# A change to a kernel

A Trainium2 kernel in raw Bass for eight cores. Each change is traced through the code before it is run; then its result is given, and at the end why.

## The inputs

From the reference program:

~~~python
kernel_name = 'mk_seq_preln_d1_jaxref_1024_bda8b1'
def setup_inputs(seed: int = 0):
    np.random.seed(seed)
    _w = jnp.asarray
    def _L0_attn_setup():
        import jax, jax.numpy as jnp
        import numpy as np
        N_HEADS = 1
        LATENT_DIM = 1024
        SCALE = 1.0 / float(np.sqrt(LATENT_DIM * N_HEADS))
        key = jax.random.key(seed)
        kx, kq, ko = jax.random.split(key, 3)
        B, S, D = (4, 4096, 1024)
        x = jax.random.normal(kx, (B, S, D), dtype=jnp.float32)
        w_qkv = jax.random.normal(kq, (3 * N_HEADS * (LATENT_DIM // N_HEADS), D), dtype=jnp.float32) * 0.02
        w_o = jax.random.normal(ko, (LATENT_DIM, N_HEADS * (LATENT_DIM // N_HEADS)), dtype=jnp.float32) * 0.02
        return {'x': x, 'w_qkv': w_qkv, 'w_o': w_o}
    _L0_attn_in = _L0_attn_setup()
    def _L0_ffn_setup():
        import jax, jax.numpy as jnp
        import numpy as np
        EPS = 1e-06
        LN_EPS = 1e-05
        def _absmean_core(W):
            gamma = jnp.mean(jnp.abs(W)) + EPS
            Ws = W / gamma
            Wq = jnp.sign(Ws) * jnp.minimum(jnp.round(jnp.abs(Ws)), 1.0)
            return (Wq, gamma)
        @jax.custom_vjp
        def absmean(W):
            return _absmean_core(W)[0]
        def _absmean_fwd(W):
            Wq, gamma = _absmean_core(W)
            return (Wq, gamma)
        def _absmean_bwd(gamma, g):
            return (g / gamma,)
        absmean.defvjp(_absmean_fwd, _absmean_bwd)
        def layernorm(x, w, b, eps=LN_EPS):
            mu = jnp.mean(x, axis=-1, keepdims=True)
            var = jnp.mean((x - mu) ** 2, axis=-1, keepdims=True)
            return (x - mu) * jax.lax.rsqrt(var + eps) * w + b
        key = jax.random.key(seed)
        k1, k2, k3 = jax.random.split(key, 3)
        d, h = (1024, 4096)
        B, T = (8, 2048)
        return {'x': jax.random.normal(k1, (B, T, d), jnp.float32), 'W_fc': jax.random.normal(k2, (h, d), jnp.float32), 'ln_w': jnp.ones((h,), jnp.float32), 'ln_b': jnp.zeros((h,), jnp.float32), 'W_proj': jax.random.normal(k3, (d, h), jnp.float32)}
    _L0_ffn_in = _L0_ffn_setup()
    _d = {
        "L0_attn_x": _L0_attn_in["x"],
        "L0_attn_w_qkv": _L0_attn_in["w_qkv"],
        "L0_attn_w_o": _L0_attn_in["w_o"],
        "L0_ffn_W_fc": _L0_ffn_in["W_fc"],
        "L0_ffn_ln_w": _L0_ffn_in["ln_w"],
        "L0_ffn_ln_b": _L0_ffn_in["ln_b"],
        "L0_ffn_W_proj": _L0_ffn_in["W_proj"],
    }
    _x0 = _d["L0_attn_x"]
    _d["L0_attn_x"] = jax.random.normal(jax.random.fold_in(jax.random.key(seed), 1), (16, 2048, 1024), dtype=_x0.dtype)
    del _x0
    return _d
~~~

## The kernel

This version passes the check below. Parts that the changes do not touch are left out, as marked.

~~~python
import numpy as np
import concourse.bass as bass
import concourse.mybir as mybir
from concourse.bass_utils import run_bass_kernel_spmd
from contextlib import ExitStack
F32 = mybir.dt.float32
I32 = mybir.dt.int32
BF16 = mybir.dt.bfloat16
F16 = mybir.dt.float16
F8 = mybir.dt.float8e4
AX = mybir.AxisListType.X
OP = mybir.AluOpType
AF = mybir.ActivationFunctionType
NCORES = 8
NT = 4096
D = 1024
H = 4096
NB = 8
NJ = 32
EPS = 1e-5
QEPS = 1e-6
INV_H = 1.0 / 4096.0
INV_W = 1.0 / float(D * H)
LSCALE = 1024.0
XO = list(range(4, 16)) + list(range(4))
SCAN0, SCAN1 = 1, 26
def scan_tiles(j):
    if not SCAN0 <= j < SCAN1:
        return []
    n = SCAN1 - SCAN0
    return list(range(32 * (j - SCAN0) // n, 32 * (j - SCAN0 + 1) // n))
def scan_on_act(t):
    return t % 2 == 1
J_GP = 27
J_QP = 29
N_QP0 = NJ - J_QP
LA = 4
K_V = 11
K_ABS = 6
def build_nc():
    nc = bass.Bass("TRN2", target_bir_lowering=False)
    dx = nc.dram_tensor("x", [NT, D], F32, kind="ExternalInput").ap()
    dwv = nc.dram_tensor("wv", [D, D], F32, kind="ExternalInput").ap()
    dwo = nc.dram_tensor("wo", [D, D], F32, kind="ExternalInput").ap()
    dwf = nc.dram_tensor("wf", [16, 128, 2048], F32, kind="ExternalInput").ap()
    dwp = nc.dram_tensor("wp", [H, D], F32, kind="ExternalInput").ap()
    dlnw = nc.dram_tensor("lnw", [128, 32], F32, kind="ExternalInput").ap()
    dlnb = nc.dram_tensor("lnb", [128, 32], F32, kind="ExternalInput").ap()
    dident = nc.dram_tensor("ident", [128, 128], F32, kind="ExternalInput").ap()
    dout = nc.dram_tensor("out", [NT, D], F32, kind="ExternalOutput").ap()
    xg = dx.rearrange("(g p) d -> g p d", p=128)
    og = dout.rearrange("(g p) d -> g p d", p=128)
    wvg = dwv.rearrange("(c p) d -> c p d", p=128)
# ... lines 54 to 56 left out
    ps = lambda n, w: es.enter_context(nc.psum_tensor(n, [128, w], F32))
    sem = lambda n: es.enter_context(nc.semaphore(n))
    top = [(nc.sbuf_base + 31) // 32 * 32]
    def at(n, shape, dt, offset):
        return nc.alloc_sbuf_tensor_at(n, shape, dt, offset=offset)
    def new(n, shape, dt, nbytes):
        o = top[0]
        top[0] += (nbytes + 31) // 32 * 32
        return at(n, shape, dt, o)
    with es:
        big = top[0]
        top[0] += 131072
        WF = at("WF", [128, NJ, D], F32, big)
        WO1 = at("WO1", [128, 4, D], F32, big + 114688)
        G = at("G", [128, NJ, 2, 512], F16, big)
        QP = at("QP", [128, NJ, D], F8, big + 65536)
        hi32 = big + 98304
        U = at("U", [128, D], F32, hi32)
        AV = [at(f"AV{k}", [128, D], F32, hi32 + 4096 * (1 + k)) for k in range(2)]
        ATT1 = at("ATT1", [128, D], F32, hi32 + 12288)
        XE = [at(f"XE{k}", [128, D], F32, hi32 + 16384 + 4096 * k) for k in range(2)]
        HLm = [at(f"HL{k}", [128, 2, D], F16, hi32 + 24576 + 4096 * k) for k in range(2)]
        wv_at = top[0]
        QF = new("QF", [128, NJ, D], F8, 32768)
        WV = at("WV", [128, 8, D], F32, wv_at)
        wo_at = top[0]
        LT = new("LT", [128, 2, 8, 512], F16, 16384)
        WO0 = at("WO0", [128, 4, D], F32, wo_at)
        XR = [new(f"XR{k}", [128, D], F32, 4096) for k in range(4)]
        ATT0 = new("ATT0", [128, D], F32, 4096)
        s_at = top[0]
        S1 = new("S1", [128, 512], F32, 2048)
        S2 = new("S2", [128, 512], F32, 2048)
        gt_at = top[0]
        GT = [new(f"GT{k}", [128, 512], F32, 2048) for k in range(2)]
        i16_at = top[0]
        GSQ = new("GSQ", [128, 512], F32, 2048)
# ... lines 94 to 96 left out
        HL = lambda gr: (HL0 if gr < 4 else HLm)[gr % 2]
        ATT = [ATT0, ATT1]
        lnw = new("lnw_c", [128, 32], F32, 128)
        lnb = new("lnb_c", [128, 32], F32, 128)
        LW = new("LW", [128, NJ, 6], BF16, 384)
# ... lines 102 to 104 left out
        def cols(n):
            a = _c[0]
            _c[0] += n
            return small[:, a:a + n]
        one = cols(1); selu = cols(1); selv = cols(1)
        mx = cols(1); icc = cols(1); cc = cols(1)
        bnp = cols(24); mv1 = cols(8); mv2 = cols(8)
# ... lines 112 to 114 left out
        pscan = cols(32)
        gsum = cols(1); tf = cols(1); tp = cols(1)
        m3 = cols(4); t3 = cols(4); rc3 = cols(4); r3 = cols(4); r3c = cols(4); nmr = cols(4)
        FB = ps("FB", 2048)
        PB = ps("PB", 2048)
        F = [FB[:, 512 * k:512 * k + 512] for k in range(4)]
        P = [PB[:, 1024 * k:1024 * k + 1024] for k in range(2)]
        d_cfg = sem("d_cfg")
        d_ring = [sem(f"d_ring{k}") for k in range(4)]
        d_wv = [sem(f"d_wv{k}") for k in range(4)]
        d_wo = [sem(f"d_wo{k}") for k in range(4)]
        d_wf = [sem(f"d_wf{k}") for k in range(16)]
# ... lines 127 to 132 left out
        v_gf = sem("v_gf"); v_tf = sem("v_tf"); v_qf = sem("v_qf")
        v_scp = sem("v_scp"); v_gp = sem("v_gp"); v_tp = sem("v_tp"); v_qp = sem("v_qp")
# ... lines 135 to 139 left out
        a_scf = sem("a_scf"); a_sf = sem("a_sf"); a_scp = sem("a_scp"); a_sp = sem("a_sp")
        a_gelu = sem("a_gelu"); a_sq = sem("a_sq")
        a_r4 = sem("a_r4"); a_l4 = sem("a_l4")
        a_ev = sem("a_ev")
        g_s1 = sem("g_s1"); g_s2 = sem("g_s2")
# ... lines 145 to 147 left out
        ring = []
# ... lines 149 to 154 left out
        at_ring = {what: 80 + m for m, what in enumerate(ring)}
        def landed(r):
            return d_ring[r % 4], 16 * (r // 4 + 1)
        def released(m):
            what, n = ring[m]
            if what == "ln2":
                return v_lo, n + 1
            if what == "att":
                return v_acc, n + 1
            return v_wa, 16 + n + 1
        block = es.enter_context(nc.Block())
        @block.sync
        def _(sync):
            sync.dma_start(out=ident[:], in_=dident[:]).then_inc(d_cfg, 16)
            sync.dma_start(out=lnw[:], in_=dlnw[:]).then_inc(d_cfg, 16)
            sync.dma_start(out=lnb[:], in_=dlnb[:]).then_inc(d_cfg, 16)
            for n in range(16):
                if n >= 4:
                    sync.wait_ge(p_sv, n - 3)
                sync.dma_start(out=XR[n % 4][:], in_=xg[XO[n], :, :]).then_inc(d_ring[n % 4], 16)
            for k in range(4):
                WO, h = (WO0, k) if k < 2 else (WO1, k - 2)
                sync.dma_start(out=WO[:, 2 * h:2 * h + 2, :],
                               in_=wog[2 * k:2 * k + 2].rearrange("c p d -> p c d")).then_inc(d_wo[k], 16)
            for k in range(16):
                if k >= 14:
                    sync.wait_ge(v_wa, 2 * (k - 14) + 14)
                sync.dma_start(out=WF[:, 2 * k:2 * k + 2, :],
                               in_=dwf[k].rearrange("p (j d) -> p j d", j=2)).then_inc(d_wf[k], 16)
            def transposes(gr):
                sync.wait_ge(v_lo, gr + 1)
                for s in range(2):
                    sync.dma_start_transpose(out=LT[:, s, :, 128 * (gr % 4):128 * (gr % 4) + 128],
                                             in_=HL(gr)[:, s, :]).then_inc(d_tr[gr % 2], 16)
            def scanned(q):
                sync.wait_ge(a_scp if scan_on_act(q) else v_scp, q // 2 + 1)
            for t in range(32):
                if t < 4:
                    sync.wait_ge(v_lo, t + 1)
                else:
                    scanned(t - 4)
                r = 16 + t
                sync.dma_start(out=XR[r % 4][:], in_=wpg[t, :, :]).then_inc(d_ring[r % 4], 16)
            for u in range(32):
                if u < 4:
                    scanned(28 + u)
                else:
                    sync.wait_ge(v_qp, u - 3)
                r = 48 + u
                sync.dma_start(out=XR[r % 4][:], in_=wpg[u, :, :]).then_inc(d_ring[r % 4], 16)
            def load(m):
                if m < 4:
                    sync.wait_ge(v_qp, 29 + m)
                else:
                    s, v = released(m - 4)
                    sync.wait_ge(s, v)
                what, n = ring[m]
                if what == "ln2":
                    src = xg[n, :, :]
                elif what == "att":
                    src = xg[16 + n, :, :]
                else:
                    src = wvg[n, :, :] if n < 8 else wog[n - 8, :, :]
                r = 80 + m
                sync.dma_start(out=XR[r % 4][:], in_=src).then_inc(d_ring[r % 4], 16)
            m = 0
            for b in range(1, NB):
# ... lines 222 to 232 left out
        def _(gpsimd):
            for j in range(NJ):
                gpsimd.wait_ge(a_gelu, j + 1)
                if j == 0:
                    gpsimd.tensor_copy(out=S1[:], in_=GT[j % 2][:]).then_inc(g_s1, 1)
                else:
                    gpsimd.wait_ge(g_s1, j)
                    gpsimd.tensor_tensor(out=S1[:], in0=S1[:], in1=GT[j % 2][:], op=OP.add).then_inc(g_s1, 1)
                gpsimd.wait_ge(a_sq, j + 1)
                if j == 0:
                    gpsimd.tensor_copy(out=S2[:], in_=GSQ[:]).then_inc(g_s2, 1)
                else:
                    gpsimd.wait_ge(g_s2, j)
                    gpsimd.tensor_tensor(out=S2[:], in0=S2[:], in1=GSQ[:], op=OP.add).then_inc(g_s2, 1)
            gpsimd.wait_ge(v_qf, 32)
            for gr in range(2):
                gpsimd.dma_start(out=XE[gr][:], in_=xg[gr, :, :]).then_inc(d_xe[gr], 16)
            for gr in range(31):
                if gr < 3:
                    gpsimd.wait_ge(v_rest, gr + 1)
                else:
                    gpsimd.wait_ge(v_pf, gr + 1)
                gpsimd.dma_start(out=og[gr, :, :], in_=XE[gr % 2][:]).then_inc(d_out[gr % 2], 16)
                if gr + 2 < 32:
                    gpsimd.wait_ge(d_out[gr % 2], 16 * (gr // 2 + 1))
                    gpsimd.dma_start(out=XE[gr % 2][:], in_=xg[gr + 2, :, :]).then_inc(d_xe[gr % 2], 16)
            for hh in range(2):
                gpsimd.wait_ge(v_pf, 32 + hh)
                gpsimd.dma_start(out=og[31, :, 512 * hh:512 * hh + 512],
                                 in_=XE[1][:, 512 * hh:512 * hh + 512]).then_inc(d_out[1], 16)
            gpsimd.wait_ge(d_out[0], 16 * 16)
            gpsimd.wait_ge(d_out[1], 16 * 17)
        @block.scalar
        def _(scalar):
            def sign_f(j):
                if j == 0:
                    scalar.wait_ge(v_tf, 1)
                scalar.activation(out=QF[:, j, :], in_=WF[:, j, :], func=AF.Sign, saturate=False,
                                  bias=tf).then_inc(a_sf, 1)
            def sign_p(u):
                s, v = landed(48 + u)
                scalar.wait_ge(s, v)
                if u == 0:
                    scalar.wait_ge(v_tp, 1)
                scalar.activation(out=QP[:, u, :], in_=XR[(48 + u) % 4][:], func=AF.Sign, saturate=False,
                                  bias=tp).then_inc(a_sp, 1)
            def ln2(b):
                scalar.wait_ge(v_rc2, b + 1)
                scalar.activation(out=r2, in_=rc2, func=AF.Sqrt, scale=LSCALE * LSCALE).then_inc(a_r2, 1)
                for g in range(4):
                    gr = 4 * b + g
                    r = at_ring[("ln2", gr)]
                    scalar.wait_ge(v_l, gr + 1)
                    if gr >= 6:
                        scalar.wait_ge(d_tr[gr % 2], 32 * (gr // 2 - 2))
                    scalar.activation(out=HL(gr)[:, 0, :], in_=XR[r % 4][:], func=AF.Copy).then_inc(a_hi, 1)
            def stats(b):
                scalar.wait_ge(v_rc3, b + 1)
                scalar.activation(out=r3, in_=rc3, func=AF.Sqrt).then_inc(a_r3, 1)
            def abs_f(k):
                scalar.wait_ge(d_wf[k], 16)
                for j in range(2 * k, 2 * k + 2):
                    if j % 2 == 0 and k >= K_V:
                        continue
                    n = j if k < K_V else K_V + k
                    if n >= 2:
                        scalar.wait_ge(a_scf, n - 1)
                    scalar.activation(out=P[n % 2], in_=WF[:, j, :], func=AF.Abs,
                                      accum_out=pscan[:, j:j + 1]).then_inc(a_scf, 1)
            def hi_0(g):
                scalar.wait_ge(v_l, g + 1)
                if g >= 2:
                    scalar.wait_ge(p_tr, 4 * (g - 2) + 4)
                scalar.activation(out=HL(g)[:, 0, :], in_=XR[XO.index(g) % 4][:], func=AF.Copy).then_inc(a_hi, 1)
            def evict_hi(g):
                for h in range(2):
                    u = 4 * g + h
                    scalar.wait_ge(p_tr, u + 1)
                    scalar.activation(out=LT[:, 0, 4 * h:4 * h + 4, 128 * g:128 * g + 128],
                                      in_=F[u % 3].rearrange("p (c t) -> p c t", t=128),
                                      func=AF.Copy).then_inc(a_ev, 1)
            scalar.preload_act_table(AF.Sqrt)
            for q in range(8):
                k = 2 * (q % 2)
                scalar.wait_ge(v_rc1, q + 1)
                scalar.activation(out=r1[:, k:k + 2], in_=rc1[:, k:k + 2], func=AF.Sqrt).then_inc(a_r1, 1)
                if 2 <= q < 6:
                    scalar.dma_start(out=WV[:, 2 * (q - 2):2 * (q - 2) + 2, :],
                                     in_=wvg[2 * (q - 2):2 * (q - 2) + 2].rearrange("c p d -> p c d")
                                     ).then_inc(d_wv[q - 2], 16)
# ... lines 323 to 339 left out
            for b in range(NB):
                for j in range(NJ):
                    c = NJ * b + j
                    if b == 0 and j + LA < NJ:
                        sign_f(j + LA)
                    scalar.wait_ge(p_fc, c + 1)
                    if c >= 2:
                        scalar.wait_ge(v_g, c - 1)
                        if c < 34:
                            scalar.wait_ge(g_s1, min(c - 1, 32))
                    scalar.activation(out=GT[c % 2][:], in_=F[j % 4], func=AF.Gelu,
                                      scale=1.0 / LSCALE).then_inc(a_gelu, 1)
                    if 1 <= c <= NJ:
                        scalar.wait_ge(g_s2, c)
                    elif c > NJ:
                        scalar.wait_ge(v_s2, c - NJ)
                    scalar.wait_ge(a_gelu, c + 1)
                    scalar.activation(out=GSQ[:], in_=GT[c % 2][:], func=AF.Square).then_inc(a_sq, 1)
                    if b == 0:
                        for t in scan_tiles(j):
                            if not scan_on_act(t):
                                continue
                            s, v = landed(16 + t)
                            scalar.wait_ge(s, v)
                            k = t // 2
                            if k >= 2:
                                scalar.wait_ge(a_scp, k - 1)
                            scalar.activation(out=P[k % 2], in_=XR[(16 + t) % 4][:], func=AF.Abs,
                                              accum_out=pscan[:, t:t + 1]).then_inc(a_scp, 1)
                        if j >= J_QP:
                            if j == J_QP:
                                scalar.wait_ge(v_qf, 24)
                            sign_p(j - J_QP)
                if b == 0:
# ... lines 374 to 396 left out
        def _(tensor):
            def spread(col, out, signal):
                last = None
                for c in range(8):
                    last = tensor.matmul(out=out[:, 128 * c:128 * c + 128],
                                         lhsT=col[:, c:c + 1].to_broadcast([128, 128]),
                                         rhs=ident[:], start=True, stop=True, skip_group_check=True)
                last.then_inc(signal, 1)
            def sums(b):
                last = None
                for q in range(4):
                    for k, S in enumerate((S1, S2)):
                        last = tensor.matmul(out=F[2][:, 2 * q + k:2 * q + k + 1],
                                             lhsT=S[:, 128 * q:128 * q + 128], rhs=one,
                                             start=True, stop=True, skip_group_check=True)
                last.then_inc(p_stat, 1)
# ... lines 413 to 417 left out
            for n in range(16):
# ... lines 419 to 422 left out
                for hh in range(2):
                    tensor.matmul(out=F[hh], lhsT=rb, rhs=XR[n % 4][:, 512 * hh:512 * hh + 512],
                                  start=(n == 0), stop=(n == 15), skip_group_check=True)
                tensor.matmul(out=F[2][:, 0:2], lhsT=rb, rhs=mv1[:, 2 * m:2 * m + 2],
                              start=(n == 0), stop=(n == 15), skip_group_check=True).then_inc(p_sv, 1)
            tensor.wait_ge(v_v, 1)
            spread(vcol, FB[:, 0:1024], p_vb)
# ... lines 430 to 456 left out
            for b in range(NB):
# ... lines 458 to 488 left out
                if b == 0:
                    O = [P[0], P[1], FB[:, 0:1024]]
                    tensor.wait_ge(v_tp, 1)
                    for j in range(NJ):
# ... lines 493 to 507 left out
                        if j == 0:
                            tensor.wait_ge(g_s1, NJ)
                            tensor.wait_ge(g_s2, NJ)
# ... lines 511 to 575 left out
        def _(vector):
            def group_stats(tile, out):
                vector.bn_stats(out=bnp[:, 0:6], in_=tile[:, 0:512])
                vector.bn_stats(out=bnp[:, 6:12], in_=tile[:, 512:1024])
                vector.drain()
                vector.bn_aggr(out=out, in_=bnp[:, 0:12])
            def split3(src, dst):
                vector.tensor_copy(out=dst(0), in_=src)
                vector.drain()
                vector.tensor_tensor(out=split[:], in0=src, in1=dst(0), op=OP.subtract)
                vector.drain()
                vector.tensor_copy(out=dst(1), in_=split[:])
                vector.drain()
                vector.tensor_tensor(out=dst(2), in0=split[:], in1=dst(1), op=OP.subtract)
            def attend(tile, row, col, c):
                return vector.scalar_tensor_tensor(out=tile, in0=tile, scalar=1.0, in1=row,
                                                   op0=OP.mult, op1=OP.mult, accum_out=col[:, c:c + 1])
            def ln2_l(b):
                for g in range(4):
                    gr = 4 * b + g
                    r = XO.index(gr) if b == 0 else at_ring[("ln2", gr)]
                    s, v = landed(r)
                    vector.wait_ge(s, v)
                    vector.tensor_tensor(out=XR[r % 4][:], in0=XR[r % 4][:], in1=ATT[b // 4][:], op=OP.add)
                    vector.drain()
                    group_stats(XR[r % 4], mv2[:, 2 * g:2 * g + 2])
                vector.drain()
                mean = mv2.rearrange("p (g k) -> p g k", k=2)[:, :, 0]
                var = mv2.rearrange("p (g k) -> p g k", k=2)[:, :, 1]
                vector.tensor_scalar(out=ve, in0=var, scalar1=EPS, scalar2=None, op0=OP.add)
                vector.drain()
                vector.reciprocal(out=rc2, in_=ve).then_inc(v_rc2, 1)
                vector.wait_ge(a_r2, b + 1)
                vector.scalar_tensor_tensor(out=nb2, in0=mean, scalar=-1.0, in1=r2, op0=OP.mult, op1=OP.mult)
                vector.drain()
                for g in range(4):
                    gr = 4 * b + g
                    r = XO.index(gr) if b == 0 else at_ring[("ln2", gr)]
                    vector.tensor_scalar(out=XR[r % 4][:], in0=XR[r % 4][:], scalar1=r2[:, g:g + 1],
                                         scalar2=nb2[:, g:g + 1], op0=OP.mult, op1=OP.add).then_inc(v_l, 1)
            def ln2_lo(gr):
                r = XO.index(gr) if gr < 4 else at_ring[("ln2", gr)]
                vector.wait_ge(v_l, gr + 1)
                vector.wait_ge(a_hi, gr + 1)
                vector.tensor_tensor(out=HL(gr)[:, 1, :], in0=XR[r % 4][:], in1=HL(gr)[:, 0, :],
                                     op=OP.subtract).then_inc(v_lo, 1)
            def ln2(b):
                ln2_l(b)
                for g in range(4):
                    ln2_lo(4 * b + g)
            def evict_lo(g):
                for h in range(2):
                    u = 4 * g + 2 + h
                    vector.wait_ge(p_tr, u + 1)
                    vector.tensor_copy(out=LT[:, 1, 4 * h:4 * h + 4, 128 * g:128 * g + 128],
                                       in_=F[u % 3].rearrange("p (c t) -> p c t", t=128)).then_inc(v_ev, 1)
            def quant_f(j):
                vector.wait_ge(a_sf, j + 1)
                vector.scalar_tensor_tensor(out=QF[:, j, :], in0=WF[:, j, :], scalar=tf, in1=QF[:, j, :],
                                            op0=OP.is_gt, op1=OP.min, saturate=False).then_inc(v_qf, 1)
            def quant_p(u):
                vector.wait_ge(a_sp, u + 1)
                vector.scalar_tensor_tensor(out=QP[:, u, :], in0=XR[(48 + u) % 4][:], scalar=tp, in1=QP[:, u, :],
                                            op0=OP.is_gt, op1=OP.min, saturate=False).then_inc(v_qp, 1)
            def threshold(src, out):
                vector.tensor_scalar(out=out, in0=src, scalar1=INV_W, scalar2=QEPS, op0=OP.mult, op1=OP.add)
                vector.drain()
                return vector.tensor_scalar(out=out, in0=out, scalar1=0.5, scalar2=None, op0=OP.mult)
# ... lines 644 to 661 left out
            def first(gr, ps):
                xe = XE[gr % 2]
                vector.wait_ge(d_xe[gr % 2], 16 * (gr // 2 + 1))
                vector.wait_ge(p_proj, gr + 1)
                vector.scalar_tensor_tensor(out=xe[:], in0=ps, scalar=r3c[:, gr:gr + 1], in1=xe[:],
                                            op0=OP.mult, op1=OP.add).then_inc(v_pf, 1)
            def rest(gr):
                xe = XE[gr % 2]
                vector.drain()
                vector.scalar_tensor_tensor(out=xe[:], in0=U[:], scalar=nmr[:, gr:gr + 1], in1=xe[:],
                                            op0=OP.mult, op1=OP.add)
                vector.drain()
                vector.tensor_tensor(out=xe[:], in0=xe[:], in1=AV[0][:], op=OP.add).then_inc(v_rest, 1)
# ... lines 675 to 743 left out
            for q in range(8):
                m = 2 * (q % 2)
                for i in range(2):
                    n = 2 * q + i
                    s, v = landed(n)
                    vector.wait_ge(s, v)
                    vector.bn_stats(out=bnp[:, 12 * i:12 * i + 6], in_=XR[n % 4][:, 0:512])
                    vector.bn_stats(out=bnp[:, 12 * i + 6:12 * i + 12], in_=XR[n % 4][:, 512:1024])
                vector.drain()
                if q >= 2:
                    vector.wait_ge(p_sv, 2 * q - 2)
                for i in range(2):
                    vector.bn_aggr(out=mv1[:, 2 * (m + i):2 * (m + i) + 2], in_=bnp[:, 12 * i:12 * i + 12])
# ... lines 757 to 771 left out
            for c in range(8):
                vector.wait_ge(d_wo[c // 2], 16)
                attend((WO0 if c < 4 else WO1)[:, c % 4, :], FB[:, 0:1024], acol, c).then_inc(v_wa, 1)
            vector.drain().then_inc(v_a, 1)
            vector.wait_ge(p_ab, 1)
# ... lines 777 to 787 left out
            for k in range(K_V, 16):
                vector.wait_ge(d_wf[k], 16)
                vector.tensor_reduce(out=pscan[:, 2 * k:2 * k + 1], in_=WF[:, 2 * k, :], axis=AX, op=OP.add,
                                     apply_absolute_value=True)
            vector.wait_ge(a_scf, 16 + K_V)
            vector.drain()
            vector.reduce_sum(out=gsum, in_=pscan, axis=AX).then_inc(v_gf, 1)
            vector.wait_ge(p_gf, 1)
            threshold(F[3][:, 0:1], tf).then_inc(v_tf, 1)
            for j in range(LA):
                quant_f(j)
            for b in range(NB):
                for j in range(NJ):
# ... lines 801 to 805 left out
                    if b == 0 and j + LA < NJ:
                        quant_f(j + LA)
                    if b >= 1:
                        vector.wait_ge(a_sq, c + 1)
                        if j == 0:
                            vector.wait_ge(p_stat, b)
                            vector.tensor_copy(out=S1[:], in_=g[:])
                            vector.tensor_copy(out=S2[:], in_=GSQ[:]).then_inc(v_s2, 1)
                        else:
                            vector.tensor_tensor(out=S1[:], in0=S1[:], in1=g[:], op=OP.add)
                            vector.tensor_tensor(out=S2[:], in0=S2[:], in1=GSQ[:], op=OP.add).then_inc(v_s2, 1)
# ... lines 817 to 819 left out
                    if b == 0:
                        for t in scan_tiles(j):
                            if scan_on_act(t):
                                continue
                            s, v = landed(16 + t)
                            vector.wait_ge(s, v)
                            vector.tensor_reduce(out=pscan[:, t:t + 1], in_=XR[(16 + t) % 4][:], axis=AX, op=OP.add,
                                                 apply_absolute_value=True).then_inc(v_scp, 1)
                        if j == SCAN1 - 1:
                            vector.wait_ge(a_scp, 16)
                            vector.drain()
                            vector.reduce_sum(out=gsum, in_=pscan, axis=AX).then_inc(v_gp, 1)
                        if j == J_GP:
                            vector.wait_ge(p_gp, 1)
                            threshold(PB[:, 2044:2045], tp).then_inc(v_tp, 1)
                        if j >= J_QP:
                            quant_p(j - J_QP)
# ... lines 837 to 893 left out
_NC_CACHE = None
def kernel(L0_attn_x, L0_attn_w_qkv, L0_attn_w_o, L0_ffn_W_fc, L0_ffn_ln_w,
# ... lines 896 to 906 left out
    if _NC_CACHE is None:
        _NC_CACHE = build_nc()
# ... lines 909 to 920 left out
~~~

## The check

Each version is built for the chip and then run in the instruction-level simulator with its race detector on. The run must end, and the outputs must be finite and agree with the reference within bounds. A version can fail by a data race, a semaphore race, a deadlock, NaN or inf, wrong values, a read of memory that it has not written, or a refusal by the build. The simulator fills memory that was never written with NaN and refuses most reads of bytes that still belong to an earlier tile.

## Change 1, to the kernel above

~~~diff
--- before.py
+++ after.py
@@ -24,19 +24,17 @@
 LSCALE = 1024.0
 XO = list(range(4, 16)) + list(range(4))
 SCAN0, SCAN1 = 1, 26
-def scan_tiles(j):
+def scan_pairs(j):
     if not SCAN0 <= j < SCAN1:
         return []
     n = SCAN1 - SCAN0
-    return list(range(32 * (j - SCAN0) // n, 32 * (j - SCAN0 + 1) // n))
-def scan_on_act(t):
-    return t % 2 == 1
+    return list(range(16 * (j - SCAN0) // n, 16 * (j - SCAN0 + 1) // n))
 J_GP = 27
 J_QP = 29
 N_QP0 = NJ - J_QP
 LA = 4
-K_V = 11
-K_ABS = 6
+K_V = (0, 8, 10, 12, 14)
+K_ABS = 8
 def build_nc():
     nc = bass.Bass("TRN2", target_bir_lowering=False)
     dx = nc.dram_tensor("x", [NT, D], F32, kind="ExternalInput").ap()
@@ -79,10 +77,14 @@
         wv_at = top[0]
         QF = new("QF", [128, NJ, D], F8, 32768)
         WV = at("WV", [128, 8, D], F32, wv_at)
-        wo_at = top[0]
+        lt_at = top[0]
         LT = new("LT", [128, 2, 8, 512], F16, 16384)
-        WO0 = at("WO0", [128, 4, D], F32, wo_at)
-        XR = [new(f"XR{k}", [128, D], F32, 4096) for k in range(4)]
+        WO0 = at("WO0", [128, 4, D], F32, lt_at)
+        XRT = new("XR", [128, 4, D], F32, 16384)
+        XR = [XRT[:, k, :] for k in range(4)]
+        XR2 = [XRT[:, 2 * k:2 * k + 2, :].rearrange("p k d -> p (k d)") for k in range(2)]
+        XS = [at(f"XS{n}", [128, D], F32, wv_at + 4096 * n) for n in range(8)]
+        XS += [at(f"XS{8 + n}", [128, D], F32, lt_at + 4096 * n) for n in range(4)] + XR
         ATT0 = new("ATT0", [128, D], F32, 4096)
         s_at = top[0]
         S1 = new("S1", [128, 512], F32, 2048)
@@ -121,6 +123,7 @@
         P = [PB[:, 1024 * k:1024 * k + 1024] for k in range(2)]
         d_cfg = sem("d_cfg")
         d_ring = [sem(f"d_ring{k}") for k in range(4)]
+        d_x = [sem(f"d_x{k}") for k in range(12)]
         d_wv = [sem(f"d_wv{k}") for k in range(4)]
         d_wo = [sem(f"d_wo{k}") for k in range(4)]
         d_wf = [sem(f"d_wf{k}") for k in range(16)]
@@ -131,7 +134,7 @@
         v_rc1 = sem("v_rc1"); v_v = sem("v_v"); v_a = sem("v_a"); v_wa = sem("v_wa"); v_att = sem("v_att")
         v_rc2 = sem("v_rc2"); v_l = sem("v_l"); v_lo = sem("v_lo")
         v_gf = sem("v_gf"); v_tf = sem("v_tf"); v_qf = sem("v_qf")
-        v_scp = sem("v_scp"); v_gp = sem("v_gp"); v_tp = sem("v_tp"); v_qp = sem("v_qp")
+        v_gp = sem("v_gp"); v_tp = sem("v_tp"); v_qp = sem("v_qp")
         v_hi = sem("v_hi"); v_s2 = sem("v_s2"); v_g = sem("v_g"); v_ev = sem("v_ev"); v_i16 = sem("v_i16")
         v_uv = sem("v_uv"); v_uvs = sem("v_uvs")
         v_rc3 = sem("v_rc3"); v_pf = sem("v_pf"); v_rest = sem("v_rest")
@@ -141,7 +144,6 @@
         a_gelu = sem("a_gelu"); a_sq = sem("a_sq")
         a_r4 = sem("a_r4"); a_l4 = sem("a_l4")
         a_ev = sem("a_ev")
-        g_s1 = sem("g_s1"); g_s2 = sem("g_s2")
         p_tr = sem("p_tr"); p_mx = sem("p_mx"); p_sv = sem("p_sv"); p_vb = sem("p_vb"); p_ab = sem("p_ab")
         p_gf = sem("p_gf"); p_gp = sem("p_gp"); p_fc = sem("p_fc"); p_proj = sem("p_proj")
         p_stat = sem("p_stat"); p_uv = sem("p_uv"); p_uvs = sem("p_uvs"); p_svb = sem("p_svb")
@@ -152,7 +154,7 @@
                 ring += [("att", n) for n in range(16)]
             if b == 3:
                 ring += [("wa", n) for n in range(16)]
-        at_ring = {what: 80 + m for m, what in enumerate(ring)}
+        at_ring = {what: 68 + m for m, what in enumerate(ring)}
         def landed(r):
             return d_ring[r % 4], 16 * (r // 4 + 1)
         def released(m):
@@ -169,11 +171,18 @@
             sync.dma_start(out=lnw[:], in_=dlnw[:]).then_inc(d_cfg, 16)
             sync.dma_start(out=lnb[:], in_=dlnb[:]).then_inc(d_cfg, 16)
             for n in range(16):
-                if n >= 4:
-                    sync.wait_ge(p_sv, n - 3)
-                sync.dma_start(out=XR[n % 4][:], in_=xg[XO[n], :, :]).then_inc(d_ring[n % 4], 16)
+                if n < 12:
+                    sync.dma_start(out=XS[n][:], in_=xg[XO[n], :, :]).then_inc(d_x[n], 16)
+                else:
+                    sync.dma_start(out=XS[n][:], in_=xg[XO[n], :, :]).then_inc(d_ring[n - 12], 16)
+            for k in range(4):
+                sync.wait_ge(p_sv, 2 * k + 2)
+                sync.dma_start(out=WV[:, 2 * k:2 * k + 2, :],
+                               in_=wvg[2 * k:2 * k + 2].rearrange("c p d -> p c d")).then_inc(d_wv[k], 16)
             for k in range(4):
                 WO, h = (WO0, k) if k < 2 else (WO1, k - 2)
+                if k < 2:
+                    sync.wait_ge(p_sv, 2 * k + 10)
                 sync.dma_start(out=WO[:, 2 * h:2 * h + 2, :],
                                in_=wog[2 * k:2 * k + 2].rearrange("c p d -> p c d")).then_inc(d_wo[k], 16)
             for k in range(16):
@@ -186,21 +195,19 @@
                 for s in range(2):
                     sync.dma_start_transpose(out=LT[:, s, :, 128 * (gr % 4):128 * (gr % 4) + 128],
                                              in_=HL(gr)[:, s, :]).then_inc(d_tr[gr % 2], 16)
-            def scanned(q):
-                sync.wait_ge(a_scp if scan_on_act(q) else v_scp, q // 2 + 1)
             for t in range(32):
                 if t < 4:
                     sync.wait_ge(v_lo, t + 1)
                 else:
-                    scanned(t - 4)
-                r = 16 + t
+                    sync.wait_ge(a_scp, (t - 4) // 2 + 1)
+                r = 4 + t
                 sync.dma_start(out=XR[r % 4][:], in_=wpg[t, :, :]).then_inc(d_ring[r % 4], 16)
             for u in range(32):
                 if u < 4:
-                    scanned(28 + u)
+                    sync.wait_ge(a_scp, 15 + u // 2)
                 else:
                     sync.wait_ge(v_qp, u - 3)
-                r = 48 + u
+                r = 36 + u
                 sync.dma_start(out=XR[r % 4][:], in_=wpg[u, :, :]).then_inc(d_ring[r % 4], 16)
             def load(m):
                 if m < 4:
@@ -215,7 +222,7 @@
                     src = xg[16 + n, :, :]
                 else:
                     src = wvg[n, :, :] if n < 8 else wog[n - 8, :, :]
-                r = 80 + m
+                r = 68 + m
                 sync.dma_start(out=XR[r % 4][:], in_=src).then_inc(d_ring[r % 4], 16)
             m = 0
             for b in range(1, NB):
@@ -231,19 +238,6 @@
                     m += 1
         @block.gpsimd
         def _(gpsimd):
-            for j in range(NJ):
-                gpsimd.wait_ge(a_gelu, j + 1)
-                if j == 0:
-                    gpsimd.tensor_copy(out=S1[:], in_=GT[j % 2][:]).then_inc(g_s1, 1)
-                else:
-                    gpsimd.wait_ge(g_s1, j)
-                    gpsimd.tensor_tensor(out=S1[:], in0=S1[:], in1=GT[j % 2][:], op=OP.add).then_inc(g_s1, 1)
-                gpsimd.wait_ge(a_sq, j + 1)
-                if j == 0:
-                    gpsimd.tensor_copy(out=S2[:], in_=GSQ[:]).then_inc(g_s2, 1)
-                else:
-                    gpsimd.wait_ge(g_s2, j)
-                    gpsimd.tensor_tensor(out=S2[:], in0=S2[:], in1=GSQ[:], op=OP.add).then_inc(g_s2, 1)
             gpsimd.wait_ge(v_qf, 32)
             for gr in range(2):
                 gpsimd.dma_start(out=XE[gr][:], in_=xg[gr, :, :]).then_inc(d_xe[gr], 16)
@@ -264,17 +258,17 @@
             gpsimd.wait_ge(d_out[1], 16 * 17)
         @block.scalar
         def _(scalar):
-            def sign_f(j):
+            def sign_f(j, n=1):
                 if j == 0:
                     scalar.wait_ge(v_tf, 1)
-                scalar.activation(out=QF[:, j, :], in_=WF[:, j, :], func=AF.Sign, saturate=False,
-                                  bias=tf).then_inc(a_sf, 1)
+                scalar.activation(out=QF[:, j:j + n, :], in_=WF[:, j:j + n, :], func=AF.Sign, saturate=False,
+                                  bias=tf).then_inc(a_sf, n)
             def sign_p(u):
-                s, v = landed(48 + u)
+                s, v = landed(36 + u)
                 scalar.wait_ge(s, v)
                 if u == 0:
                     scalar.wait_ge(v_tp, 1)
-                scalar.activation(out=QP[:, u, :], in_=XR[(48 + u) % 4][:], func=AF.Sign, saturate=False,
+                scalar.activation(out=QP[:, u, :], in_=XR[(36 + u) % 4][:], func=AF.Sign, saturate=False,
                                   bias=tp).then_inc(a_sp, 1)
             def ln2(b):
                 scalar.wait_ge(v_rc2, b + 1)
@@ -290,20 +284,23 @@
                 scalar.wait_ge(v_rc3, b + 1)
                 scalar.activation(out=r3, in_=rc3, func=AF.Sqrt).then_inc(a_r3, 1)
             def abs_f(k):
+                if k in K_V:
+                    return
+                n = k - sum(v < k for v in K_V)
                 scalar.wait_ge(d_wf[k], 16)
-                for j in range(2 * k, 2 * k + 2):
-                    if j % 2 == 0 and k >= K_V:
-                        continue
-                    n = j if k < K_V else K_V + k
-                    if n >= 2:
-                        scalar.wait_ge(a_scf, n - 1)
-                    scalar.activation(out=P[n % 2], in_=WF[:, j, :], func=AF.Abs,
-                                      accum_out=pscan[:, j:j + 1]).then_inc(a_scf, 1)
+                if n >= 1:
+                    scalar.wait_ge(a_scf, n)
+                if k < 15:
+                    scalar.activation(out=PB[:].rearrange("p (j d) -> p j d", j=2), in_=WF[:, 2 * k:2 * k + 2, :],
+                                      func=AF.Abs, accum_out=pscan[:, k:k + 1]).then_inc(a_scf, 1)
+                else:
+                    scalar.activation(out=P[0], in_=WF[:, 31, :], func=AF.Abs,
+                                      accum_out=pscan[:, 16:17]).then_inc(a_scf, 1)
             def hi_0(g):
                 scalar.wait_ge(v_l, g + 1)
                 if g >= 2:
                     scalar.wait_ge(p_tr, 4 * (g - 2) + 4)
-                scalar.activation(out=HL(g)[:, 0, :], in_=XR[XO.index(g) % 4][:], func=AF.Copy).then_inc(a_hi, 1)
+                scalar.activation(out=HL(g)[:, 0, :], in_=XR[g][:], func=AF.Copy).then_inc(a_hi, 1)
             def evict_hi(g):
                 for h in range(2):
                     u = 4 * g + h
@@ -316,10 +313,6 @@
                 k = 2 * (q % 2)
                 scalar.wait_ge(v_rc1, q + 1)
                 scalar.activation(out=r1[:, k:k + 2], in_=rc1[:, k:k + 2], func=AF.Sqrt).then_inc(a_r1, 1)
-                if 2 <= q < 6:
-                    scalar.dma_start(out=WV[:, 2 * (q - 2):2 * (q - 2) + 2, :],
-                                     in_=wvg[2 * (q - 2):2 * (q - 2) + 2].rearrange("c p d -> p c d")
-                                     ).then_inc(d_wv[q - 2], 16)
             for k in range(K_ABS):
                 abs_f(k)
             scalar.wait_ge(v_rc2, 1)
@@ -340,32 +333,26 @@
             for b in range(NB):
                 for j in range(NJ):
                     c = NJ * b + j
-                    if b == 0 and j + LA < NJ:
-                        sign_f(j + LA)
+                    if b == 0 and j % 2 == 0 and j + LA < NJ:
+                        sign_f(j + LA, 2)
                     scalar.wait_ge(p_fc, c + 1)
                     if c >= 2:
                         scalar.wait_ge(v_g, c - 1)
-                        if c < 34:
-                            scalar.wait_ge(g_s1, min(c - 1, 32))
                     scalar.activation(out=GT[c % 2][:], in_=F[j % 4], func=AF.Gelu,
                                       scale=1.0 / LSCALE).then_inc(a_gelu, 1)
-                    if 1 <= c <= NJ:
-                        scalar.wait_ge(g_s2, c)
-                    elif c > NJ:
-                        scalar.wait_ge(v_s2, c - NJ)
+                    if c >= 1:
+                        scalar.wait_ge(v_s2, c)
                     scalar.wait_ge(a_gelu, c + 1)
                     scalar.activation(out=GSQ[:], in_=GT[c % 2][:], func=AF.Square).then_inc(a_sq, 1)
                     if b == 0:
-                        for t in scan_tiles(j):
-                            if not scan_on_act(t):
-                                continue
-                            s, v = landed(16 + t)
-                            scalar.wait_ge(s, v)
-                            k = t // 2
-                            if k >= 2:
-                                scalar.wait_ge(a_scp, k - 1)
-                            scalar.activation(out=P[k % 2], in_=XR[(16 + t) % 4][:], func=AF.Abs,
-                                              accum_out=pscan[:, t:t + 1]).then_inc(a_scp, 1)
+                        for k in scan_pairs(j):
+                            for t in (2 * k, 2 * k + 1):
+                                s, v = landed(4 + t)
+                                scalar.wait_ge(s, v)
+                            if k >= 1:
+                                scalar.wait_ge(a_scp, k)
+                            scalar.activation(out=PB[:], in_=XR2[k % 2], func=AF.Abs,
+                                              accum_out=pscan[:, k:k + 1]).then_inc(a_scp, 1)
                         if j >= J_QP:
                             if j == J_QP:
                                 scalar.wait_ge(v_qf, 24)
@@ -421,7 +408,7 @@
                     tensor.wait_ge(a_r1, n // 2 + 1)
                 rb = r1[:, m:m + 1].to_broadcast([128, 128])
                 for hh in range(2):
-                    tensor.matmul(out=F[hh], lhsT=rb, rhs=XR[n % 4][:, 512 * hh:512 * hh + 512],
+                    tensor.matmul(out=F[hh], lhsT=rb, rhs=XS[n][:, 512 * hh:512 * hh + 512],
                                   start=(n == 0), stop=(n == 15), skip_group_check=True)
                 tensor.matmul(out=F[2][:, 0:2], lhsT=rb, rhs=mv1[:, 2 * m:2 * m + 2],
                               start=(n == 0), stop=(n == 15), skip_group_check=True).then_inc(p_sv, 1)
@@ -506,8 +493,7 @@
                             if j == 31:
                                 last.then_inc(p_proj, 1)
                         if j == 0:
-                            tensor.wait_ge(g_s1, NJ)
-                            tensor.wait_ge(g_s2, NJ)
+                            tensor.wait_ge(v_s2, NJ)
                             sums(0)
                     tensor.wait_ge(v_rc3, 1)
                     last = None
@@ -593,7 +579,7 @@
             def ln2_l(b):
                 for g in range(4):
                     gr = 4 * b + g
-                    r = XO.index(gr) if b == 0 else at_ring[("ln2", gr)]
+                    r = gr if b == 0 else at_ring[("ln2", gr)]
                     s, v = landed(r)
                     vector.wait_ge(s, v)
                     vector.tensor_tensor(out=XR[r % 4][:], in0=XR[r % 4][:], in1=ATT[b // 4][:], op=OP.add)
@@ -610,11 +596,11 @@
                 vector.drain()
                 for g in range(4):
                     gr = 4 * b + g
-                    r = XO.index(gr) if b == 0 else at_ring[("ln2", gr)]
+                    r = gr if b == 0 else at_ring[("ln2", gr)]
                     vector.tensor_scalar(out=XR[r % 4][:], in0=XR[r % 4][:], scalar1=r2[:, g:g + 1],
                                          scalar2=nb2[:, g:g + 1], op0=OP.mult, op1=OP.add).then_inc(v_l, 1)
             def ln2_lo(gr):
-                r = XO.index(gr) if gr < 4 else at_ring[("ln2", gr)]
+                r = gr if gr < 4 else at_ring[("ln2", gr)]
                 vector.wait_ge(v_l, gr + 1)
                 vector.wait_ge(a_hi, gr + 1)
                 vector.tensor_tensor(out=HL(gr)[:, 1, :], in0=XR[r % 4][:], in1=HL(gr)[:, 0, :],
@@ -629,13 +615,18 @@
                     vector.wait_ge(p_tr, u + 1)
                     vector.tensor_copy(out=LT[:, 1, 4 * h:4 * h + 4, 128 * g:128 * g + 128],
                                        in_=F[u % 3].rearrange("p (c t) -> p c t", t=128)).then_inc(v_ev, 1)
-            def quant_f(j):
-                vector.wait_ge(a_sf, j + 1)
-                vector.scalar_tensor_tensor(out=QF[:, j, :], in0=WF[:, j, :], scalar=tf, in1=QF[:, j, :],
-                                            op0=OP.is_gt, op1=OP.min, saturate=False).then_inc(v_qf, 1)
+            def abs_f(k):
+                vector.wait_ge(d_wf[k], 16)
+                vector.tensor_reduce(out=pscan[:, k:k + 1], in_=WF[:, 2 * k:2 * k + 2, :].rearrange("p j d -> p (j d)"),
+                                     axis=AX, op=OP.add, apply_absolute_value=True)
+            def quant_f(j, n=1):
+                vector.wait_ge(a_sf, j + n)
+                vector.scalar_tensor_tensor(out=QF[:, j:j + n, :], in0=WF[:, j:j + n, :], scalar=tf,
+                                            in1=QF[:, j:j + n, :], op0=OP.is_gt, op1=OP.min,
+                                            saturate=False).then_inc(v_qf, n)
             def quant_p(u):
                 vector.wait_ge(a_sp, u + 1)
-                vector.scalar_tensor_tensor(out=QP[:, u, :], in0=XR[(48 + u) % 4][:], scalar=tp, in1=QP[:, u, :],
+                vector.scalar_tensor_tensor(out=QP[:, u, :], in0=XR[(36 + u) % 4][:], scalar=tp, in1=QP[:, u, :],
                                             op0=OP.is_gt, op1=OP.min, saturate=False).then_inc(v_qp, 1)
             def threshold(src, out):
                 vector.tensor_scalar(out=out, in0=src, scalar1=INV_W, scalar2=QEPS, op0=OP.mult, op1=OP.add)
@@ -745,10 +736,12 @@
                 m = 2 * (q % 2)
                 for i in range(2):
                     n = 2 * q + i
-                    s, v = landed(n)
-                    vector.wait_ge(s, v)
-                    vector.bn_stats(out=bnp[:, 12 * i:12 * i + 6], in_=XR[n % 4][:, 0:512])
-                    vector.bn_stats(out=bnp[:, 12 * i + 6:12 * i + 12], in_=XR[n % 4][:, 512:1024])
+                    if n < 12:
+                        vector.wait_ge(d_x[n], 16)
+                    else:
+                        vector.wait_ge(d_ring[n - 12], 16)
+                    vector.bn_stats(out=bnp[:, 12 * i:12 * i + 6], in_=XS[n][:, 0:512])
+                    vector.bn_stats(out=bnp[:, 12 * i + 6:12 * i + 12], in_=XS[n][:, 512:1024])
                 vector.drain()
                 if q >= 2:
                     vector.wait_ge(p_sv, 2 * q - 2)
@@ -773,6 +766,7 @@
                 vector.wait_ge(d_wo[c // 2], 16)
                 attend((WO0 if c < 4 else WO1)[:, c % 4, :], FB[:, 0:1024], acol, c).then_inc(v_wa, 1)
             vector.drain().then_inc(v_a, 1)
+            abs_f(0)
             vector.wait_ge(p_ab, 1)
             vector.tensor_copy(out=ATT0[:], in_=FB[:, 0:1024]).then_inc(v_att, 1)
             vector.drain()
@@ -785,13 +779,13 @@
             ln2_lo(3)
             evict_lo(2)
             evict_lo(3)
-            for k in range(K_V, 16):
-                vector.wait_ge(d_wf[k], 16)
-                vector.tensor_reduce(out=pscan[:, 2 * k:2 * k + 1], in_=WF[:, 2 * k, :], axis=AX, op=OP.add,
-                                     apply_absolute_value=True)
-            vector.wait_ge(a_scf, 16 + K_V)
-            vector.drain()
-            vector.reduce_sum(out=gsum, in_=pscan, axis=AX).then_inc(v_gf, 1)
+            for k in K_V[1:]:
+                abs_f(k)
+            vector.wait_ge(d_wf[15], 16)
+            vector.tensor_reduce(out=pscan[:, 15:16], in_=WF[:, 30, :], axis=AX, op=OP.add, apply_absolute_value=True)
+            vector.wait_ge(a_scf, 16 - len(K_V))
+            vector.drain()
+            vector.reduce_sum(out=gsum, in_=pscan[:, 0:17], axis=AX).then_inc(v_gf, 1)
             vector.wait_ge(p_gf, 1)
             threshold(F[3][:, 0:1], tf).then_inc(v_tf, 1)
             for j in range(LA):
@@ -803,32 +797,24 @@
                     g = GT[c % 2]
                     vector.tensor_scalar(out=G[:, j, 0, :], in0=g[:], scalar1=lnw[:, j:j + 1], scalar2=None,
                                          op0=OP.mult).then_inc(v_hi, 1)
-                    if b == 0 and j + LA < NJ:
-                        quant_f(j + LA)
-                    if b >= 1:
-                        vector.wait_ge(a_sq, c + 1)
-                        if j == 0:
+                    if b == 0 and j % 2 == 0 and j + LA < NJ:
+                        quant_f(j + LA, 2)
+                    vector.wait_ge(a_sq, c + 1)
+                    if j == 0:
+                        if b >= 1:
                             vector.wait_ge(p_stat, b)
-                            vector.tensor_copy(out=S1[:], in_=g[:])
-                            vector.tensor_copy(out=S2[:], in_=GSQ[:]).then_inc(v_s2, 1)
-                        else:
-                            vector.tensor_tensor(out=S1[:], in0=S1[:], in1=g[:], op=OP.add)
-                            vector.tensor_tensor(out=S2[:], in0=S2[:], in1=GSQ[:], op=OP.add).then_inc(v_s2, 1)
+                        vector.tensor_copy(out=S1[:], in_=g[:])
+                        vector.tensor_copy(out=S2[:], in_=GSQ[:]).then_inc(v_s2, 1)
+                    else:
+                        vector.tensor_tensor(out=S1[:], in0=S1[:], in1=g[:], op=OP.add)
+                        vector.tensor_tensor(out=S2[:], in0=S2[:], in1=GSQ[:], op=OP.add).then_inc(v_s2, 1)
                     vector.wait_ge(v_hi, c + 1)
                     vector.scalar_tensor_tensor(out=G[:, j, 1, :], in0=g[:], scalar=lnw[:, j:j + 1],
                                                 in1=G[:, j, 0, :], op0=OP.mult, op1=OP.subtract).then_inc(v_g, 1)
                     if b == 0:
-                        for t in scan_tiles(j):
-                            if scan_on_act(t):
-                                continue
-                            s, v = landed(16 + t)
-                            vector.wait_ge(s, v)
-                            vector.tensor_reduce(out=pscan[:, t:t + 1], in_=XR[(16 + t) % 4][:], axis=AX, op=OP.add,
-                                                 apply_absolute_value=True).then_inc(v_scp, 1)
                         if j == SCAN1 - 1:
                             vector.wait_ge(a_scp, 16)
-                            vector.drain()
-                            vector.reduce_sum(out=gsum, in_=pscan, axis=AX).then_inc(v_gp, 1)
+                            vector.reduce_sum(out=gsum, in_=pscan[:, 0:16], axis=AX).then_inc(v_gp, 1)
                         if j == J_GP:
                             vector.wait_ge(p_gp, 1)
                             threshold(PB[:, 2044:2045], tp).then_inc(v_tp, 1)
~~~

### Trace

1. The hunks, in order.
- `scan_tiles`/`scan_on_act` become `scan_pairs`. `K_V` becomes a tuple and `K_ABS` goes from 6 to 8.
- `XR` becomes four slices of one `XRT`. `XR2` gives pair views. `XS` gives 16 x tiles over `WV`, `WO0` and `XR`.
- `d_x[12]` is added; `v_scp`, `g_s1` and `g_s2` go. Ring bases move from 16/48/80 to 4/36/68.
- Sync: x loads lose their waits, and WV loads move here from the scalar queue. WO0 loads gain waits. The wp loads wait on `a_scp`.
- GpSimd: the S1/S2 loop goes.
- Scalar: `sign_f` takes two tiles. `abs_f` covers two tiles into all of `PB`. Scans go by pairs, and `v_s2` is waited for from c = 1.
- Tensor: rhs is `XS[n]`; the batch 0 sums wait on `v_s2`.
- Vector: ring indices, `abs_f`, `quant_f(j, 2)`, S1/S2 in batch 0, and no wp scan.

2. Memory names. `XR[k] = XRT[:, k, :]` is [128, 1024], and every visible use slices it in two dimensions, which fits. `XS0..7` take 8 × 4096 = 32768 bytes at `wv_at`, exactly WV/QF. `XS8..11` take 16384 bytes at `lt_at`, exactly LT/WO0. `XS[12..15]` are `XR`, defined two lines earlier. `XRT` takes the same 16384 bytes as four XR tiles did, so SBUF does not grow.

3. Can a WV or WO0 load overwrite an x tile still in use? WV load k covers `XS[2k]` and `XS[2k+1]` and waits for `p_sv >= 2k+2`. For k = 0 that is 2, so the matmuls of tiles 0 and 1 are done; for k = 3 it is 8. WO0 load 0 covers XS8 and XS9 and waits for 10; load 1 covers XS10 and XS11 and waits for 12. The other reader is `bn_stats`, and the matmuls sit behind `a_r1`, which sits behind `v_rc1`, produced after those statistics. `p_sv` rises on the last matmul of a tile, and the Trainium skill (TensorE page) has matmuls complete in program order. The `p_sv` waits close it.

4. Can sync stall? It needs `p_sv` up to 12 before WO1 and WF. `p_sv` needs the 16 x loads, which are issued first without waits, plus vector and scalar work on them. Scalar reaches its first `d_wf` wait only after all eight Sqrt steps. WF 14 and 15 wait for `v_wa` 14 and 16, which need `d_wo`, issued earlier on sync. No cycle appears.

5. Ring counts. Each `d_ring[k]` gets one x load (12+k), eight wp scan loads and eight wp quantise loads. `landed(4+t)`: t = 0 gives 16·2 = 32, the second increment. t = 31 gives r = 35, ring 3, 16·9, the ninth. `landed(36)` is 16·10, the tenth. r = 68 gives 16·18, the eighteenth, after 17. All bases are multiples of 4, so slots agree. `ln2_l` with b = 0 uses r = gr: `XO[12+gr] = gr`, slot gr, value 16. Matches.

6. Slot reuse in the scan. Pair k reads slots 0,1 for even k and 2,3 for odd k. Load t = 4 waits for `a_scp` 1 (pair 0); t = 6 waits for 2; t = 31 waits for 27//2+1 = 14, and pair 13 held tiles 26 and 27 in slots 2 and 3. u = 0 waits for 15 and u = 3 for 16. For t < 4 the wait on `v_lo` t+1 follows the last read of `XR[t]`, since `ln2_lo` itself waits for `a_hi`. Each load trails its reader.

7. Scan schedule. n = 25. j = 1 gives range(0, 0); j = 2 gives [0]; j = 13 gives range(7, 8); j = 25 gives range(15, 16). All 16 pairs are covered. At j = 25 vector waits for `a_scp` 16 after its own S1/S2 and G work. Scalar reaches pair 15 having needed only `v_s2` 25, `v_g` 24 and the loads behind `a_scp` 14. No deadlock. The removed `drain` protected vector's own pscan writes, and none remain there; all 16 columns come from scalar, behind `a_scp`.

8. The WF sum. Scalar takes k = 1–7, 9, 11, 13 and 15: 11 instructions. `n` runs 0..10 (k = 15: 15−5 = 10, wait 10), and vector waits for 16−5 = 11. Columns: 0..14 one per k, column 15 WF tile 30 by vector, column 16 WF tile 31 by scalar. The sum over 0:17 counts 32 tiles once, every column written, with a drain before it. The scalar calls for k ≥ 8 lie in left-out lines.

9. Operands. `PB[:]` as [128, 2, 1024] matches `WF[:, 2k:2k+2, :]`. The output is 2048 fp32 elements, under the ScalarE limit of 4K in PSUM, and 1024-wide outputs already spanned two banks. The accumulator adds along the free dimension by the skill's ScalarE table page. Vector's `tensor_reduce` flattens to [128, 2048], so axis X takes both tiles. Do other engines touch PB meanwhile? Batch 0 transposes use `F[u % 3]` in FB and `p_gf` uses `F[3]`. Column 2044 is read by vector only after `p_gp`, a signal whose input is summed after all 16 scans. Consecutive PB writes wait on `a_scf` or `a_scp`.

10. Paired signs. Even j from 0 to 26 give tiles 4..31. At j = 0 `a_sf` reaches 4+2 = 6, which `quant_f(4, 2)` waits for; at j = 26 it reaches 32. `v_qf` moves 4, 6, ..., 32 and is ahead of tile j at every step. `then_inc(a_sf, n)` adds 2. The skill's overview lists compute semaphores as stepping by 1, so this is a question of legality. `then_inc` takes a count, but no printed line settles whether 2 is accepted; a small build risk stays open.

11. G and QP over WF. G[j] lies over WF[j//2], already quantised. QP lies over WF 16..23, and scalar waits for `v_qf` 24 before `sign_p(0)`. XE lies over WF 28 and 29, and GpSimd's load still waits for `v_qf` 32. Removing the GpSimd loop moves that load earlier but not ahead of those readers.

12. S1/S2 in batch 0. Vector waits for `a_sq` c+1, adds g and GSQ, and increments `v_s2`, then `v_g`. Scalar overwrites GSQ after `v_s2 >= c`: c = 1 needs 1, c = 31 needs 31, c = 32 needs 32. GT[c % 2] is rewritten after `v_g >= c-1`, issued after the S1 add of c−2 on the strictly in-order VectorE queue. The removed `g_s1` waits guarded only GpSimd reads. Tensor's batch 0 sums wait for `v_s2` 32, the full count. S1's next overwrite waits for `p_stat` b.

13. `v_s2` now runs 32 higher in batches 1–7. Every printed wait was moved with it. The later batches' tensor waits before `sums(b)` are left out, so nothing is concluded from them.

14. Weighing. No printed line yields a race, deadlock or unwritten read. The riskiest new access is the WV and WO0 loads over live x tiles, closed by `sync.wait_ge(p_sv, 2 * k + 2)` and `2 * k + 10`. Residual doubt lies in the step of 2 on compute semaphores and in the shifted `v_s2` count, where a stale threshold would show as a data race on S1/S2. The forecast is a pass.

Verdict before the run: it passes the check (chance of passing: 74 in 100).

### Result

The version passed the check. It also gave the right result on a Trainium2 chip.

## Why change 1 passed

A near version read memory that it had not written, or went out of bounds:

~~~text
RuntimeError: Attempt to read data for sbuf tensor XRpair0_63 (id: 26) accessed memory that's potentially conflicting with
  - XR0_59 (line 59, 
~~~

From that version to this one:

~~~diff
--- before.py
+++ after.py
@@ -81,7 +81,7 @@
         LT = new("LT", [128, 2, 8, 512], F16, 16384)
         WO0 = at("WO0", [128, 4, D], F32, lt_at)
-        xr_at = top[0]
-        XR = [new(f"XR{k}", [128, D], F32, 4096) for k in range(4)]
-        XR2 = [at(f"XRpair{k}", [128, 2 * D], F32, xr_at + 8192 * k) for k in range(2)]
+        XRT = new("XR", [128, 4, D], F32, 16384)
+        XR = [XRT[:, k, :] for k in range(4)]
+        XR2 = [XRT[:, 2 * k:2 * k + 2, :].rearrange("p k d -> p (k d)") for k in range(2)]
         XS = [at(f"XS{n}", [128, D], F32, wv_at + 4096 * n) for n in range(8)]
         XS += [at(f"XS{8 + n}", [128, D], F32, lt_at + 4096 * n) for n in range(4)] + XR
@@ -352,5 +352,5 @@
                             if k >= 1:
                                 scalar.wait_ge(a_scp, k)
-                            scalar.activation(out=PB[:], in_=XR2[k % 2][:], func=AF.Abs,
+                            scalar.activation(out=PB[:], in_=XR2[k % 2], func=AF.Abs,
                                               accum_out=pscan[:, k:k + 1]).then_inc(a_scp, 1)
                         if j >= J_QP:
~~~

The riskiest new access is the pair scan `in_=XR2[k % 2]`. It reads two wp tiles that sync loaded separately through `out=XR[r % 4][:]`. It holds because `XRT = new("XR", [128, 4, D], F32, 16384)` is one tensor: `XR[k]` and `XR2[k]` are views of it, so writer and reader use one name. Pair k = 0 reads slots 0 and 1, written as tiles 0 and 1.

In the near version the bytes were written under four tensors from `new(f"XR{k}", ...)` and read through another tensor, `at(f"XRpair{k}", ...)`, at the same addresses. The message, which is cut off, names that pair: a read of `XRpair0_63` conflicts with `XR0_59`. The deciding rule comes from the check's text and the message: most reads are refused when their bytes still belong to another tensor. How the near version behaves on a chip is not run.

The other overlays follow the rule. `XS[0]` to `XS[11]` are loaded and read as `XS`; `WV` and `WO0` are then loaded under their own names, behind waits on `p_sv`; `XS[12]` to `XS[15]` are `XR` itself.

The trace in hindsight. The forecast was right, but the deciding point was only half met. Step 2 set out the names without asking who writes the bytes read as `XR2`, and step 14 ranked the `WV` and `WO0` loads as riskiest.

Step 2, "every visible use slices it in two dimensions": `XR[r % 4][:]` has one index. Step 7, "having needed only `v_s2` 25, `v_g` 24": at c = 25 scalar also waits for `p_fc` 26, and pair 15 itself for `a_scp` 15. Step 9, "Consecutive PB writes wait on `a_scf` or `a_scp`": the first scan (`if k >= 1`) waits on neither; `v_tf`, behind `a_scf` 11, precedes it. Step 12, "guarded only GpSimd reads": `tensor.wait_ge(g_s1, NJ)` guarded the tensor queue's read of `S1`.

The pass settles step 10's doubt over `then_inc` by 2 and step 13's over `v_s2`. Steps 8, 9 and 13 leaned on left-out lines.

To carry over. When a change makes one read span several buffers that were written separately, check that reader and writers are views of one tensor, since the simulator refuses most reads of bytes that belong to another tensor even at the same address.
